# A change to a kernel

A Trainium2 kernel in raw Bass. Each change is traced through the code before it is run; then its result is given, and at the end why.

## The inputs

The reference program's inputs, by name, type and shape:

~~~text
L0_attn_x: float32 [8, 512, 512]
L0_attn_W: float32 [512, 512]
L0_attn_target_W: float32 [512, 512]
L0_attn_delta_W: float32 [512, 512]
L0_ffn_W_syn: float32 [2048, 512]
L0_ffn_b_syn: float32 [2048]
L0_ffn_W_out: float32 [512, 2048]
L0_ffn_b_out: float32 [512]
L0_ffn_gamma: float32 [512]
L0_ffn_beta: float32 [512]
~~~

## The kernel

This version passes the check below.

~~~python
import concourse.bass as bass
from concourse import mybir
from contextlib import ExitStack
FP32 = mybir.dt.float32
FP16 = mybir.dt.float16
I32 = mybir.dt.int32
ALU = mybir.AluOpType
ACT = mybir.ActivationFunctionType
AX = mybir.AxisListType.X
P = 128
TOK, D, N = 4096, 512, 2048
TILES = TOK // P
PAIRS = TILES // 2
KD = D // P
KN = N // P
QB = 4
HALF = N // 2
NZ = 256
BANK = 512
TOPK = max(1, int(N * (1.0 - 0.9)))
LN_EPS = 1e-5
H_LIMIT = 16384.0
X_SCALE = 512.0
U_SCALE = X_SCALE * X_SCALE
VAR_EPS = LN_EPS * X_SCALE * X_SCALE
ROUNDS = 5
SPREAD = 1.2965
MIDDLE = TOPK - 4.5
SIGN_MID = 2 * MIDDLE - N
SLOPE = 0.9 / (2 * N * 0.1755)
DAMP = 0.4
GATE = 8.5
T_MIN = 1e-18
LOWEST = -3.0e38
L_SEL, L_MM3, L_LN2, L_OUT = 4, 5, 6, 7
A_LN1, A_MM1 = 2, 3
FIRST, LAST = -A_MM1, TILES - 1 + L_OUT
ZS, XS, OS, CS = 6, 9, 3, ROUNDS
def live(t):
    return 0 <= t < TILES
def upto(t):
    return min(max(t + 1, 0), TILES)
def postln_kernel(nc, x, xT, wT, dwT, w_synT, b_syn, w_outT, b_out, gamma, beta, out):
    ctx = ExitStack()
    with ctx:
        def sb(name, shape, dt=FP32):
            return ctx.enter_context(nc.sbuf_tensor(name, shape, dt))
        def pb(name, shape, dt=FP32):
            return ctx.enter_context(nc.psum_tensor(name, shape, dt))
        def sem(name):
            return ctx.enter_context(nc.semaphore(name))
        def wait(eng, s, value):
            if value > 0:
                eng.wait_ge(s, value)
        t_syn = sb("t_syn", [P, KD, N], FP16)
        t_out = sb("t_out", [P, KN, D], FP16)
        weff = sb("weff", [P, KD, D])
        bias_z = sb("bias_z", [P, N])
        vecs = sb("vecs", [P, 3, D])
        bout_s, gamma_s, beta_s = vecs[:, 0, :], vecs[:, 1, :], vecs[:, 2, :]
        ones = sb("ones", [P, P])
        place = sb("place", [P, 8])
        cst = sb("cst", [P, 4])
        xT_sb = sb("xT_sb", [P, 2, KD, 2 * P])
        x1s = sb("x1s", [P, XS, D])
        x1b = sb("x1b", [P, 2, D])
        x1g = sb("x1g", [P, 2, D])
        xh = sb("xh", [P, 2, 2, D], FP16)
        xhT = sb("xhT", [P, 2, 2 * KD, P], FP16)
        z_sb = sb("z_sb", [P, ZS, N])
        w_sb = sb("w_sb", [P, N])
        hh = sb("hh", [P, 2, 2, N], FP16)
        hT = sb("hT", [P, 2, 2, KN, P], FP16)
        junk = sb("junk", [P, 2, N], FP16)
        junk_ln = sb("junk_ln", [P, 3, D], FP16)
        y_sb = sb("y_sb", [P, 2, D])
        sums = sb("sums", [P, 2, 2])
        nmean = sb("nmean", [P, 2, 2])
        ss = sb("ss", [P, 2, 3])
        var = sb("var", [P, 2, 3])
        rs = sb("rs", [P, 2, 3])
        b3 = sb("b3", [P, 2])
        t_col = sb("t_col", [P, CS])
        ng = sb("ng", [P, CS])
        dev = sb("dev", [P, 2, CS])
        signs = sb("signs", [P, CS])
        tmp = sb("tmp", [P, 8, CS])
        start = sb("start", [P, 4])
        m8 = sb("m8", [P, 2, 8])
        pick = sb("pick", [P, 2, 8])
        thr = sb("thr", [P, 2])
        hit = sb("hit", [P, 2])
        ok = sb("ok", [P, 2])
        flag = sb("flag", [1, 1], I32)
        psyn = sb("psyn", [P, KD])
        nsyn = sb("nsyn", [P, 1])
        pout = sb("pout", [P, KD])
        wsum = sb("wsum", [P, KD])
        wmean = sb("wmean", [P, KD])
        part = sb("part", [P, 3])
        part_out = sb("part_out", [P, 1])
        sc = sb("sc", [P, 20])
        b_in = sb("b_in", [P, KN])
        b_sq = sb("b_sq", [P, KN])
        z_ps = pb("z_ps", [P, 2, HALF])
        u_ps = pb("u_ps", [P, BANK])
        o_ps = [pb(f"o_ps{k}", [P, BANK]) for k in range(OS)]
        neg = hT[:, 0, 0, :, :].rearrange("p k t -> p (k t)")
        syn_in = [z_sb[:, k, :] for k in range(KD)]
        out_in = [z_sb[:, KD + k, :] for k in range(2)] + \
                 [hh[:, k, :, :].rearrange("p h n -> p (h n)").bitcast(FP32) for k in range(2)]
        dw_in = w_sb[:, :].rearrange("p (k n) -> p k n", k=KD)
        ident = y_sb[:, 0, 0:P]
        x_loaded = [sem(f"x_loaded{j}") for j in range(2)]
        weff_loaded = sem("weff_loaded")
        syn_loaded = [sem(f"syn_loaded{k}") for k in range(KD)]
        out_loaded = [sem(f"out_loaded{k}") for k in range(KD)]
        vec_loaded = sem("vec_loaded")
        bsyn_loaded = sem("bsyn_loaded")
        b_loaded = sem("b_loaded")
        stored = [sem(f"stored{j}") for j in range(2)]
        pool_setup = sem("pool_setup")
        consts_made = sem("consts_made")
        weff_made = sem("weff_made")
        vecs_made = sem("vecs_made")
        abs_summed = sem("abs_summed")
        nnz_summed = sem("nnz_summed")
        part_summed = sem("part_summed")
        sums_ready = sem("sums_ready")
        scaled = sem("scaled")
        t_syn_made = sem("t_syn_made")
        t_out_made = sem("t_out_made")
        setup_step = sem("setup_step")
        b_norm2 = sem("b_norm2")
        b_norm = sem("b_norm")
        sigma_var = sem("sigma_var")
        sigma_step = sem("sigma_step")
        u_ready = sem("u_ready")
        sq_done = [sem(f"sq_done{k}") for k in range(3)]
        neg_means = sem("neg_means")
        ln_var = sem("ln_var")
        rs_ready = sem("rs_ready")
        b3_ready = sem("b3_ready")
        x1_ready = sem("x1_ready")
        x_hi = sem("x_hi")
        x_lo = sem("x_lo")
        xT_done = [sem(f"xT_done{j}") for j in range(2)]
        z_ready = sem("z_ready")
        z_evac = sem("z_evac")
        t_reset = sem("t_reset")
        counted = sem("counted")
        update_step = sem("update_step")
        updated = sem("updated")
        masked = sem("masked")
        max8_done = sem("max8_done")
        thr_made = sem("thr_made")
        selected = sem("selected")
        flag_ready = sem("flag_ready")
        flag_read = sem("flag_read")
        h_made = sem("h_made")
        h_hi = sem("h_hi")
        h_lo = sem("h_lo")
        hiT = [sem(f"hiT{j}") for j in range(2)]
        loT = [sem(f"loT{j}") for j in range(2)]
        x1b_made = sem("x1b_made")
        x1g_made = sem("x1g_made")
        m3_done = sem("m3_done")
        r_made = sem("r_made")
        centred = sem("centred")
        v_made = sem("v_made")
        y_ready = sem("y_ready")
        def ln_no(s):
            return s + A_LN1 + 1
        def mean_no(s):
            return s - L_LN2 + 1
        def counts_to(s):
            return sum(upto(s - r) for r in range(ROUNDS))
        block = ctx.enter_context(nc.Block())
        @block.sync
        def _(sp):
            xT_v = xT.rearrange("(k p) t -> p k t", p=P)
            out_v = out.rearrange("(t p) d -> p t d", p=P)
            syn_v = w_synT.rearrange("(k p) n -> p k n", p=P)
            outw_v = w_outT.rearrange("(k p) d -> p k d", p=P)
            def load(pair):
                j = pair % 2
                wait(sp, u_ready, 2 * pair - 2)
                sp.dma_start(xT_sb[:, j, :, :], xT_v[:, :, pair * 2 * P:(pair + 1) * 2 * P]).then_inc(x_loaded[j], 16)
            sp.dma_start(weff[:, :, :], wT.rearrange("(k p) n -> p k n", p=P)).then_inc(weff_loaded, 16)
            sp.dma_start(dw_in, dwT.rearrange("(k p) n -> p k n", p=P)).then_inc(weff_loaded, 16)
            load(0)
            for k in range(KD):
                sp.dma_start(syn_in[k], syn_v[:, k, :]).then_inc(syn_loaded[k], 16)
            sp.dma_start(b_in[:, :], b_syn.rearrange("(p a) -> p a", p=P)).then_inc(b_loaded, 16)
            sp.dma_start(bias_z[:, :], b_syn.rearrange("(a n) -> a n", a=1).broadcast_to([P, N]))\
                .then_inc(bsyn_loaded, 16)
            load(1)
            for k in range(KD):
                dst = out_in[k].rearrange("p (c d) -> p c d", d=D)
                sp.dma_start(dst, outw_v[:, QB * k:QB * (k + 1), :]).then_inc(out_loaded[k], 16)
            for k, src in enumerate((b_out, gamma, beta)):
                sp.dma_start(vecs[:, k, :], src.rearrange("(a n) -> a n", a=1).broadcast_to([P, D])).then_inc(vec_loaded, 16)
            def transpose_x(t):
                j = t % 2
                sp.wait_ge(x_hi, t + 1)
                sp.wait_ge(x_lo, t + 1)
                wait(sp, z_ready, 2 * t - 2)
                sp.dma_start_transpose(out=xhT[:, j, :, :], in_=xh[:, j, :, :].rearrange("p h d -> p (h d)"))\
                    .then_inc(xT_done[j], 16)
            def transpose_hi(t):
                j = t % 2
                sp.wait_ge(h_hi, t + 1)
                wait(sp, m3_done, t - 1)
                sp.dma_start_transpose(out=hT[:, j, 0, :, :], in_=hh[:, j, 0, :]).then_inc(hiT[j], 16)
            def transpose_lo(t):
                j = t % 2
                sp.wait_ge(h_lo, t + 1)
                wait(sp, m3_done, t - 1)
                sp.dma_start_transpose(out=hT[:, j, 1, :, :], in_=hh[:, j, 1, :]).then_inc(loT[j], 16)
            def store(t):
                j = t % 2
                sp.wait_ge(y_ready, t + 1)
                sp.dma_start(out_v[:, t:t + 1, :], y_sb[:, j:j + 1, :]).then_inc(stored[j], 16)
            for s in range(FIRST, LAST + 1):
                if live(s - L_MM3):
                    transpose_lo(s - L_MM3)
                if s % 2 and 2 <= (s + 5) // 2 < PAIRS:
                    load((s + 5) // 2)
                if live(s + A_LN1):
                    transpose_x(s + A_LN1)
                if live(s - L_OUT):
                    store(s - L_OUT)
                if live(s - L_SEL):
                    transpose_hi(s - L_SEL)
            for j in range(2):
                sp.wait_ge(stored[j], 16 * (TILES // 2))
        @block.gpsimd
        def _(pool):
            g = nc.gpsimd
            made = 0
            for ap, value in ((ident, 0.0), (ones[:, :], 1.0), (cst[:, 0:3], -0.5), (cst[:, 3:4], 0.5),
                              (sums[:, :, :], 0.0), (ss[:, :, :], 0.0), (nmean[:, :, :], 0.0), (t_col[:, :], 0.0),
                              (ng[:, :], 0.0), (dev[:, :, :], 0.0), (signs[:, :], 0.0)):
                g.memset(ap, value).then_inc(pool_setup, 1)
                made += 1
            for k in range(8):
                g.memset(place[:, k:k + 1], float(N - 2 * (TOPK - 1 - k))).then_inc(pool_setup, 1)
                made += 1
            pool.wait_ge(pool_setup, made)
            g.affine_select(out=ident, in_=ident, compare_op=ALU.not_equal, fill=1.0, base=0,
                            pattern=[[-1, P]], channel_multiplier=1).then_inc(consts_made, 1)
            pool.wait_ge(consts_made, 1)
            def bias_norm():
                pool.wait_ge(b_norm2, 1)
                g.tensor_tensor(sc[:, 3:4], sc[:, 16:17], cst[:, 3:4], ALU.pow).then_inc(b_norm, 1)
            def scale_vecs():
                pool.wait_ge(vec_loaded, 48)
                g.tensor_scalar(vecs[:, :, :], vecs[:, :, :], X_SCALE, None, ALU.mult).then_inc(vecs_made, 1)
            def sigma():
                pool.wait_ge(sigma_var, 1)
                g.tensor_tensor(start[:, 0:1], sc[:, 14:15], cst[:, 3:4], ALU.pow).then_inc(sigma_step, 1)
                pool.wait_ge(sigma_step, 1)
                g.tensor_scalar(start[:, 1:2], start[:, 0:1], SPREAD, sc[:, 18:19], ALU.mult, ALU.add).then_inc(sigma_step, 1)
                g.tensor_scalar(start[:, 2:3], start[:, 0:1], -SLOPE, None, ALU.mult).then_inc(sigma_step, 1)
                pool.wait_ge(sigma_step, 3)
            def means(s):
                j, d, e = s % 2, s - L_LN2, s - L_OUT
                wait(pool, r_made, upto(d))
                wait(pool, v_made, upto(e))
                wait(pool, sq_done[1], upto(d - 2))
                wait(pool, sq_done[2], upto(e - 2))
                g.tensor_scalar(nmean[:, j, :], sums[:, j, :], -1.0 / D, None, ALU.mult).then_inc(neg_means, 1)
            def scales(s):
                j, a, d, e = s % 2, s + A_LN1, s - L_LN2, s - L_OUT
                wait(pool, sq_done[0], upto(a))
                wait(pool, sq_done[1], upto(d))
                wait(pool, sq_done[2], upto(e))
                g.tensor_scalar(var[:, j, :], ss[:, j, :], 1.0 / D, VAR_EPS, ALU.mult, ALU.add).then_inc(ln_var, 1)
                pool.wait_ge(ln_var, ln_no(s))
                g.tensor_tensor(rs[:, j, :], var[:, j, :], cst[:, 0:3], ALU.pow).then_inc(rs_ready, 1)
                if live(e):
                    pool.wait_ge(rs_ready, ln_no(s))
                    g.tensor_tensor(b3[:, j:j + 1], nmean[:, j, 1:2], rs[:, j, 2:3], ALU.mult).then_inc(b3_ready, 1)
            def add_bout(t):
                pool.wait_ge(x1_ready, t + 1)
                wait(pool, r_made, t - 1)
                g.tensor_tensor(x1b[:, t % 2, :], x1s[:, t % XS, :], bout_s, ALU.add).then_inc(x1b_made, 1)
            def add_beta(t):
                wait(pool, v_made, t - 1)
                g.tensor_tensor(x1g[:, t % 2, :], x1s[:, t % XS, :], beta_s, ALU.add).then_inc(x1g_made, 1)
            steps_made = [0]
            def step(ins):
                steps_made[0] += 1
                ins.then_inc(update_step, 1)
                return steps_made[0]
            def update(s):
                new, old = dev[:, s % 2, :], dev[:, (s + 1) % 2, :]
                q = [tmp[:, k, :] for k in range(8)]
                pool.wait_ge(counted, counts_to(s - 1))
                wait(pool, selected, upto(s - L_SEL - 1))
                made_dev = step(g.tensor_scalar(new, signs[:, :], SIGN_MID, None, ALU.add))
                pool.wait_ge(update_step, made_dev)
                crossed = step(g.tensor_tensor(q[0], new, old, ALU.mult))
                squared = step(g.tensor_tensor(q[1], new, new, ALU.mult))
                pool.wait_ge(update_step, crossed)
                damp = step(g.tensor_scalar(q[2], q[0], 0.0, -DAMP, ALU.is_lt, ALU.mult))
                pool.wait_ge(update_step, squared)
                far = step(g.tensor_scalar(q[3], q[1], GATE ** 2, None, ALU.is_gt))
                pool.wait_ge(update_step, damp)
                less = step(g.tensor_tensor(q[4], q[2], ng[:, :], ALU.mult))
                pool.wait_ge(update_step, far)
                moved = step(g.tensor_tensor(q[5], q[3], new, ALU.mult))
                pool.wait_ge(update_step, less)
                slope = step(g.tensor_tensor(ng[:, :], ng[:, :], q[4], ALU.add))
                pool.wait_ge(update_step, max(slope, moved))
                by = step(g.tensor_tensor(q[6], q[5], ng[:, :], ALU.mult))
                pool.wait_ge(update_step, by)
                at = step(g.tensor_tensor(q[7], t_col[:, :], q[6], ALU.add))
                pool.wait_ge(update_step, at)
                g.tensor_scalar(t_col[:, :], q[7], T_MIN, None, ALU.max).then_inc(updated, 1)
                pool.wait_ge(updated, s)
            def reset(t):
                c = t % CS
                step(g.tensor_copy(t_col[:, c:c + 1], start[:, 1:2]))
                step(g.tensor_copy(ng[:, c:c + 1], start[:, 2:3]))
                last = step(g.memset(dev[:, t % 2, c:c + 1], 0.0))
                pool.wait_ge(update_step, last)
            for s in range(FIRST, LAST + 1):
                if s == -1:
                    bias_norm()
                if s == 0:
                    sigma()
                if 1 <= s <= TILES + ROUNDS - 2:
                    update(s)
                if live(s):
                    reset(s)
                if live(s + A_LN1) or live(s - L_LN2) or live(s - L_OUT):
                    scales(s)
                l, d = s + 1 - L_MM3, s + 1 - L_LN2
                if s == 2:
                    scale_vecs()
                if live(s - L_SEL):
                    pool.wait_ge(h_made, s - L_SEL + 1)
                if live(l):
                    if l == 0:
                        pool.wait_ge(vecs_made, 1)
                    add_bout(l)
                if live(d):
                    add_beta(d)
                if live(d) or live(d - 1):
                    means(s + 1)
        @block.scalar
        def _(act):
            a_ = nc.scalar
            for k in range(KD):
                act.wait_ge(syn_loaded[k], 16)
                wait(act, abs_summed, k - 1)
                a_.activation(junk[:, k % 2, :], syn_in[k], ACT.Abs, accum_out=psyn[:, k:k + 1]).then_inc(abs_summed, 1)
            def sum_out(k):
                act.wait_ge(out_loaded[k], 16)
                act.wait_ge(nnz_summed, 1)
                act.wait_ge(abs_summed, KD + k - 1)
                a_.activation(junk[:, k % 2, :], out_in[k], ACT.Abs, accum_out=pout[:, k:k + 1]).then_inc(abs_summed, 1)
            def sum_nnz():
                act.wait_ge(t_syn_made, KD)
                act.wait_ge(abs_summed, KD)
                a_.activation(junk[:, 0, 0:KD * NZ].rearrange("p (k n) -> p k n", k=KD), t_syn[:, :, 0:NZ], ACT.Square,
                              accum_out=nsyn[:, :]).then_inc(nnz_summed, 1)
            def square1(s, t):
                act.wait_ge(u_ready, t + 1)
                wait(act, ln_var, ln_no(s - 2))
                wait(act, sq_done[0], t)
                a_.activation(junk_ln[:, 0, :], u_ps[:, :], ACT.Square, scale=1.0 / X_SCALE,
                              accum_out=ss[:, s % 2, 0:1]).then_inc(sq_done[0], 1)
            def square2(s, t):
                act.wait_ge(neg_means, mean_no(s))
                act.wait_ge(r_made, t + 1)
                wait(act, ln_var, ln_no(s - 2))
                wait(act, sq_done[1], t)
                a_.activation(junk_ln[:, 1, :], o_ps[t % OS][:, :], ACT.Square, bias=nmean[:, s % 2, 0:1],
                              accum_out=ss[:, s % 2, 1:2]).then_inc(sq_done[1], 1)
            def square3(s, t):
                act.wait_ge(neg_means, mean_no(s))
                act.wait_ge(v_made, t + 1)
                wait(act, ln_var, ln_no(s - 2))
                wait(act, sq_done[2], t)
                a_.activation(junk_ln[:, 2, :], o_ps[t % OS][:, :], ACT.Square, bias=nmean[:, s % 2, 1:2],
                              accum_out=ss[:, s % 2, 2:3]).then_inc(sq_done[2], 1)
            done = [0]
            def count(t, r):
                if r == 0:
                    act.wait_ge(z_evac, 2 * t + 2)
                    wait(act, updated, t)
                    bias = start[:, 1:2]
                else:
                    act.wait_ge(updated, t + r)
                    bias = t_col[:, t % CS:t % CS + 1]
                if t == 0 and r == 0:
                    act.wait_ge(sigma_step, 3)
                    act.wait_ge(abs_summed, 2 * KD)
                wait(act, counted, done[0] - 1)
                a_.activation(junk[:, done[0] % 2, :], z_sb[:, t % ZS, :], ACT.Sign, bias=bias,
                              scale=-1.0, accum_out=signs[:, t % CS:t % CS + 1]).then_inc(counted, 1)
                done[0] += 1
            def ln1_out(s, t):
                act.wait_ge(rs_ready, ln_no(s))
                wait(act, x1g_made, t - XS + 1)
                a_.activation(x1s[:, t % XS, :], u_ps[:, :], ACT.Copy, scale=rs[:, s % 2, 0:1]).then_inc(x1_ready, 1)
            def hi_x(t):
                act.wait_ge(x1_ready, t + 1)
                wait(act, xT_done[t % 2], 16 * (t // 2))
                a_.activation(xh[:, t % 2, 0, :], x1s[:, t % XS, :], ACT.Copy).then_inc(x_hi, 1)
            def ln3_out(s, t):
                act.wait_ge(b3_ready, t + 1)
                wait(act, stored[t % 2], 16 * (t // 2))
                a_.activation(y_sb[:, t % 2, :], o_ps[t % OS][:, :], ACT.Identity, bias=b3[:, s % 2:s % 2 + 1],
                              scale=rs[:, s % 2, 2:3]).then_inc(y_ready, 1)
            def hi_h(t):
                act.wait_ge(h_made, t + 1)
                wait(act, h_lo, t - 1)
                wait(act, hiT[t % 2], 16 * (t // 2))
                a_.activation(hh[:, t % 2, 0, :], z_sb[:, t % ZS, :], ACT.Copy).then_inc(h_hi, 1)
            for s in range(FIRST, LAST + 1):
                m, f, n = s, s - L_SEL, s + 1
                if live(f):
                    count(f, 4)
                if live(s - 3):
                    count(s - 3, 3)
                if live(s + A_LN1):
                    ln1_out(s, s + A_LN1)
                    hi_x(s + A_LN1)
                if live(s - L_OUT):
                    ln3_out(s, s - L_OUT)
                if live(s - 2):
                    count(s - 2, 2)
                if live(s - 1):
                    count(s - 1, 1)
                if live(f):
                    hi_h(f)
                if s == -1:
                    sum_nnz()
                if s in (-1, 0):
                    sum_out(2 * s + 2)
                    sum_out(2 * s + 3)
                if live(m):
                    count(m, 0)
                if live(n + A_LN1):
                    square1(n, n + A_LN1)
                if live(n - L_LN2):
                    square2(n, n - L_LN2)
                if live(n - L_OUT):
                    square3(n, n - L_OUT)
        @block.vector
        def _(dve):
            v = nc.vector
            nstep = [0]
            def link(ins):
                nstep[0] += 1
                ins.then_inc(setup_step, 1)
                dve.wait_ge(setup_step, nstep[0])
            def ternary(dst, src, hi, lo, done, k):
                wait(dve, done, k)
                part_neg = neg[:, 0:src.shape[-1]]
                link(v.tensor_scalar(part_neg, src, lo, None, ALU.is_lt))
                v.scalar_tensor_tensor(dst, src, hi, part_neg, ALU.is_gt, ALU.subtract).then_inc(done, 1)
            def first_weights():
                dve.wait_ge(weff_loaded, 32)
                link(v.tensor_tensor(weff[:, :, :], weff[:, :, :], dw_in, ALU.add))
                dve.wait_ge(consts_made, 1)
                for k in range(KD):
                    at = weff[:, k, k * P:(k + 1) * P]
                    v.tensor_tensor(at, at, ident, ALU.add).then_inc(setup_step, 1)
                nstep[0] += KD
                dve.wait_ge(setup_step, nstep[0])
                for k in range(KD):
                    v.tensor_scalar(weff[:, k, :], weff[:, k, :], U_SCALE, None, ALU.mult, ALU.add,
                                    accum_out=wsum[:, k:k + 1]).then_inc(setup_step, 1)
                nstep[0] += KD
                dve.wait_ge(setup_step, nstep[0])
                link(v.tensor_scalar(wmean[:, :], wsum[:, :], -1.0 / D, None, ALU.mult))
                for k in range(KD):
                    v.tensor_scalar(weff[:, k, :], weff[:, k, :], wmean[:, k:k + 1], None, ALU.add).then_inc(weff_made, 1)
            def first_sums():
                dve.wait_ge(b_loaded, 16)
                v.tensor_reduce(part[:, 1:2], b_in[:, :], AX, ALU.add).then_inc(setup_step, 1)
                nstep[0] += 1
                link(v.tensor_tensor(b_sq[:, :], b_in[:, :], b_in[:, :], ALU.mult))
                link(v.tensor_reduce(part[:, 2:3], b_sq[:, :], AX, ALU.add))
                dve.wait_ge(abs_summed, KD)
                v.tensor_reduce(part[:, 0:1], psyn[:, :], AX, ALU.add).then_inc(part_summed, 1)
                dve.wait_ge(sums_ready, 1)
                link(v.tensor_scalar(sc[:, 0:1], o_ps[0][:, 0:1], 1.0 / (N * D), None, ALU.mult))
                link(v.tensor_scalar(sc[:, 1:2], sc[:, 0:1], 1e-8, 0.5, ALU.add, ALU.mult))
                link(v.tensor_scalar(sc[:, 2:3], sc[:, 1:2], -1.0, None, ALU.mult))
                v.tensor_copy(sc[:, 16:17], o_ps[0][:, 2:3]).then_inc(b_norm2, 1)
                link(v.tensor_scalar(sc[:, 17:18], o_ps[0][:, 1:2], 1.0 / N, None, ALU.mult))
            def scaling():
                dve.wait_ge(b_norm, 1)
                link(v.scalar_tensor_tensor(sc[:, 4:5], sc[:, 0:1], float(D), sc[:, 3:4], ALU.mult, ALU.add))
                link(v.tensor_scalar(sc[:, 4:5], sc[:, 4:5], 1e-20, None, ALU.max))
                link(v.tensor_scalar(sc[:, 5:6].bitcast(I32), sc[:, 4:5].bitcast(I32), 0x7F800000, None,
                                     ALU.bitwise_and))
                link(v.reciprocal(sc[:, 6:7], sc[:, 5:6]))
                link(v.tensor_scalar(sc[:, 6:7], sc[:, 6:7], H_LIMIT, None, ALU.mult))
                link(v.tensor_scalar(sc[:, 7:8], sc[:, 0:1], sc[:, 6:7], 1.0 / X_SCALE, ALU.mult, ALU.mult))
                dve.wait_ge(bsyn_loaded, 16)
                link(v.tensor_scalar(bias_z[:, :], bias_z[:, :], sc[:, 6:7], None, ALU.mult))
            def spread():
                link(v.tensor_scalar(sc[:, 18:19], sc[:, 17:18], sc[:, 6:7], None, ALU.mult))
                link(v.tensor_scalar(sc[:, 12:13], sc[:, 16:17], sc[:, 6:7], 1.0 / N, ALU.mult, ALU.mult))
                link(v.tensor_scalar(sc[:, 13:14], sc[:, 18:19], sc[:, 18:19], None, ALU.mult))
                link(v.scalar_tensor_tensor(sc[:, 12:13], sc[:, 12:13], sc[:, 6:7], sc[:, 13:14], ALU.mult, ALU.subtract))
                link(v.tensor_scalar(sc[:, 12:13], sc[:, 12:13], 0.0, None, ALU.max))
                link(v.tensor_scalar(sc[:, 13:14], sc[:, 7:8], sc[:, 7:8], X_SCALE * X_SCALE / NZ, ALU.mult, ALU.mult))
                dve.wait_ge(sums_ready, 2)
                v.scalar_tensor_tensor(sc[:, 14:15], o_ps[1][:, 0:1], sc[:, 13:14], sc[:, 12:13], ALU.mult, ALU.add)\
                    .then_inc(sigma_var, 1)
            def out_part():
                dve.wait_ge(abs_summed, 2 * KD)
                v.tensor_reduce(part_out[:, :], pout[:, :], AX, ALU.add).then_inc(part_summed, 1)
            def out_scale():
                dve.wait_ge(sums_ready, 3)
                link(v.tensor_scalar(sc[:, 8:9], o_ps[2][:, 0:1], 1.0 / (N * D), None, ALU.mult))
                link(v.tensor_scalar(sc[:, 9:10], sc[:, 8:9], 1e-8, 0.5, ALU.add, ALU.mult))
                link(v.tensor_scalar(sc[:, 10:11], sc[:, 9:10], -1.0, None, ALU.mult))
                link(v.tensor_scalar(sc[:, 11:12], sc[:, 5:6], sc[:, 8:9], X_SCALE / H_LIMIT, ALU.mult, ALU.mult))
            def out_weights(k):
                ternary(t_out[:, QB * k:QB * (k + 1), :].rearrange("p c d -> p (c d)"), out_in[k],
                        sc[:, 9:10], sc[:, 10:11], t_out_made, k)
            def lo_h(t):
                j = t % 2
                dve.wait_ge(h_hi, t + 1)
                wait(dve, loT[j], 16 * (t // 2))
                v.tensor_tensor(hh[:, j, 1, :], z_sb[:, t % ZS, :], hh[:, j, 0, :], ALU.subtract).then_inc(h_lo, 1)
            def below(t):
                dve.wait_ge(updated, t + ROUNDS - 1)
                wait(dve, max8_done, t)
                z = z_sb[:, t % ZS, :]
                v.scalar_tensor_tensor(w_sb[:, :], z, t_col[:, t % CS:t % CS + 1], z, ALU.is_le, ALU.mult)\
                    .then_inc(masked, 1)
            def top8(t):
                dve.wait_ge(masked, t + 1)
                v.max(out=m8[:, t % 2, :], in_=w_sb[:, :]).then_inc(max8_done, 1)
            def select(t):
                j, c = t % 2, t % CS
                dve.wait_ge(max8_done, t + 1)
                dve.wait_ge(counted, counts_to(t + L_SEL - 1) + 1)
                v.tensor_scalar(pick[:, j, :], place[:, :], signs[:, c:c + 1], None, ALU.is_equal, ALU.add,
                                accum_out=hit[:, j:j + 1]).then_inc(thr_made, 1)
                dve.wait_ge(thr_made, 2 * t + 1)
                v.scalar_tensor_tensor(ok[:, j:j + 1], m8[:, j, 0:1], t_col[:, c:c + 1], hit[:, j:j + 1],
                                       ALU.is_lt, ALU.mult).then_inc(selected, 1)
                v.scalar_tensor_tensor(pick[:, j, :], place[:, :], signs[:, c:c + 1], m8[:, j, :],
                                       ALU.is_equal, ALU.mult, accum_out=thr[:, j:j + 1]).then_inc(thr_made, 1)
            def evac(t, c):
                dve.wait_ge(z_ready, 2 * t + c + 1)
                if c == 0:
                    wait(dve, h_lo, t - ZS + 1)
                v.scalar_tensor_tensor(z_sb[:, t % ZS, c * HALF:(c + 1) * HALF], z_ps[:, c, :], sc[:, 7:8],
                                       bias_z[:, c * HALF:(c + 1) * HALF], ALU.mult, ALU.add).then_inc(z_evac, 1)
            def lo_x(t):
                j = t % 2
                dve.wait_ge(x_hi, t + 1)
                wait(dve, xT_done[j], 16 * (t // 2))
                v.tensor_tensor(xh[:, j, 1, :], x1s[:, t % XS, :], xh[:, j, 0, :], ALU.subtract).then_inc(x_lo, 1)
            def general(t):
                j = t % 2
                dve.wait_ge(flag_ready, t + 1)
                v.tensor_copy(flag[:, :], z_ps[0:1, 0, 0:1]).then_inc(flag_read, 1)
                dve.wait_ge(flag_read, t + 1)
                good = dve.value_load(flag[0:1, 0:1], min_val=0, max_val=P)
                with dve.If(good != P):
                    v.tensor_copy(w_sb[:, :], z_sb[:, t % ZS, :])
                    dve.drain()
                    full, last = divmod(TOPK - 1, 8)
                    with dve.Fori(0, full):
                        v.max(out=m8[:, j, :], in_=w_sb[:, :])
                        dve.drain()
                        v.match_replace(out=w_sb[:, :], in_to_replace=m8[:, j, :], in_values=w_sb[:, :],
                                        imm_value=LOWEST)
                        dve.drain()
                    v.max(out=m8[:, j, :], in_=w_sb[:, :])
                    dve.drain()
                    v.tensor_scalar(thr[:, j:j + 1], m8[:, j, last:last + 1], 0.0, None, ALU.max)
                    dve.drain()
            def hidden(t):
                dve.wait_ge(thr_made, 2 * t + 2)
                z = z_sb[:, t % ZS, :]
                v.scalar_tensor_tensor(z, z, thr[:, t % 2:t % 2 + 1], z, ALU.is_ge, ALU.mult).then_inc(h_made, 1)
            def centre(s, t):
                dve.wait_ge(rs_ready, ln_no(s))
                v.scalar_tensor_tensor(o_ps[t % OS][:, :], o_ps[t % OS][:, :], nmean[:, s % 2, 0:1], gamma_s,
                                       ALU.add, ALU.mult).then_inc(centred, 1)
            def add_v(s, t):
                dve.wait_ge(centred, t + 1)
                dve.wait_ge(x1g_made, t + 1)
                wait(dve, neg_means, mean_no(s - 1))
                v.scalar_tensor_tensor(o_ps[t % OS][:, :], o_ps[t % OS][:, :], rs[:, s % 2, 1:2], x1g[:, t % 2, :],
                                       ALU.mult, ALU.add, accum_out=sums[:, (s + 1) % 2, 1:2]).then_inc(v_made, 1)
            def add_r(s, t):
                dve.wait_ge(m3_done, t + 1)
                dve.wait_ge(x1b_made, t + 1)
                wait(dve, neg_means, mean_no(s - 1))
                v.scalar_tensor_tensor(o_ps[t % OS][:, :], o_ps[t % OS][:, :], sc[:, 11:12], x1b[:, t % 2, :],
                                       ALU.mult, ALU.add, accum_out=sums[:, (s + 1) % 2, 0:1]).then_inc(r_made, 1)
            first_weights()
            first_sums()
            for c in range(2):
                for k in range(KD):
                    ternary(t_syn[:, k, c * HALF:(c + 1) * HALF], syn_in[k][:, c * HALF:(c + 1) * HALF],
                            sc[:, 1:2], sc[:, 2:3], t_syn_made, c * KD + k)
                lo_x(c)
            scaling()
            for s in range(FIRST, LAST + 1):
                m, f, l, d = s, s - L_SEL, s - L_MM3, s - L_LN2
                if live(l):
                    lo_h(l)
                if live(m):
                    evac(m, 0)
                    evac(m, 1)
                if s == 0:
                    spread()
                    out_part()
                if live(f):
                    below(f)
                    top8(f)
                    select(f)
                if live(s + A_LN1) and s >= 0:
                    lo_x(s + A_LN1)
                if s == 1:
                    out_scale()
                    out_weights(0)
                    out_weights(1)
                if s in (2, 3):
                    out_weights(s)
                if live(f):
                    general(f)
                    hidden(f)
                if live(d):
                    centre(s, d)
                    add_v(s, d)
                if live(l):
                    add_r(s, l)
        @block.tensor
        def _(pe):
            mm = nc.tensor.matmul
            def mm1(t):
                j = (t // 2) % 2
                pe.wait_ge(x_loaded[j], 16 * (t // 4 + 1))
                wait(pe, x1_ready, t)
                for k in range(KD):
                    last = mm(u_ps[:, :], xT_sb[:, j, k, (t % 2) * P:(t % 2 + 1) * P], weff[:, k, :],
                              start=k == 0, stop=k == KD - 1)
                last.then_inc(u_ready, 1)
            def mm2(t, c):
                j = t % 2
                if c == 0:
                    pe.wait_ge(xT_done[j], 16 * (t // 2 + 1))
                    wait(pe, flag_read, t - L_SEL)
                wait(pe, z_evac, 2 * t + c - 1)
                for k in range(KD):
                    for h in range(2):
                        for b in range(HALF // BANK):
                            n0 = c * HALF + b * BANK
                            last = mm(z_ps[:, c, b * BANK:(b + 1) * BANK], xhT[:, j, h * KD + k, :],
                                      t_syn[:, k, n0:n0 + BANK], start=k == 0 and h == 0,
                                      stop=k == KD - 1 and h == 1)
                last.then_inc(z_ready, 1)
            def mm3_hi(t):
                j = t % 2
                pe.wait_ge(hiT[j], 16 * (t // 2 + 1))
                wait(pe, y_ready, t - OS + 1)
                for c in range(KN):
                    mm(o_ps[t % OS][:, :], hT[:, j, 0, c, :], t_out[:, c, :], start=c == 0, stop=False)
            def mm3_lo(t):
                j = t % 2
                pe.wait_ge(loT[j], 16 * (t // 2 + 1))
                for c in range(KN):
                    last = mm(o_ps[t % OS][:, :], hT[:, j, 1, c, :], t_out[:, c, :], start=False, stop=c == KN - 1)
                last.then_inc(m3_done, 1)
            def flags(s, t):
                pe.wait_ge(selected, t + 1)
                pe.wait_ge(z_evac, 2 * upto(s))
                wait(pe, flag_read, t)
                mm(z_ps[0:1, 0, 0:1], ones[:, 0:1], ok[:, t % 2:t % 2 + 1], start=True, stop=True).then_inc(flag_ready, 1)
            def total(dst, src, made, count):
                pe.wait_ge(made, count)
                mm(dst, ones[:, :], src, start=True, stop=True).then_inc(sums_ready, 1)
            pe.wait_ge(consts_made, 1)
            pe.wait_ge(weff_made, KD)
            for s in range(FIRST, LAST + 1):
                f, l, n = s - L_SEL, s - L_MM3, s + 1
                if live(l):
                    if l == 0:
                        pe.wait_ge(t_out_made, KD)
                    mm3_hi(l)
                    mm3_lo(l)
                if live(f):
                    flags(s, f)
                if live(s + A_MM1):
                    mm1(s + A_MM1)
                if live(n):
                    if n == 0:
                        pe.wait_ge(t_syn_made, KD)
                    mm2(n, 0)
                    if n == 0:
                        pe.wait_ge(t_syn_made, 2 * KD)
                    mm2(n, 1)
                if s == FIRST:
                    total(o_ps[0][:, 0:3], part[:, :], part_summed, 1)
                if n == 0:
                    total(o_ps[1][:, 0:1], nsyn[:, :], nnz_summed, 1)
                if n == 1:
                    total(o_ps[2][:, 0:1], part_out[:, :], part_summed, 2)
_INS = ["x", "xT", "wT", "dwT", "w_synT", "b_syn", "w_outT", "b_out", "gamma", "beta"]
def kernel(L0_attn_x, L0_attn_W, L0_attn_target_W, L0_attn_delta_W, L0_ffn_W_syn, L0_ffn_b_syn, L0_ffn_W_out,
           L0_ffn_b_out, L0_ffn_gamma, L0_ffn_beta):
    import numpy as np
    import concourse.bacc as bacc
    from concourse.bass_utils import run_bass_kernel_spmd
    x = np.asarray(L0_attn_x)
    shape = x.shape
    x = x.reshape(TOK, D)
    host = {"x": x, "xT": x.T, "wT": np.asarray(L0_attn_W).T, "dwT": np.asarray(L0_attn_delta_W).T,
            "w_synT": np.asarray(L0_ffn_W_syn).T, "b_syn": np.asarray(L0_ffn_b_syn),
            "w_outT": np.asarray(L0_ffn_W_out).T, "b_out": np.asarray(L0_ffn_b_out),
            "gamma": np.asarray(L0_ffn_gamma), "beta": np.asarray(L0_ffn_beta)}
    nc = bacc.Bacc("TRN2", target_bir_lowering=False, num_devices=1)
    arrays, args = {}, []
    for name in _INS:
        a = np.ascontiguousarray(host[name])
        arrays[f"in_{name}"] = a
        args.append(nc.dram_tensor(f"in_{name}", a.shape, mybir.dt.from_np(a.dtype), kind="ExternalInput").ap())
    args.append(nc.dram_tensor("out_y", (TOK, D), FP32, kind="ExternalOutput").ap())
    postln_kernel(nc, *args)
    r = run_bass_kernel_spmd(nc, [arrays], core_ids=[0])
    return r.results[0]["out_y"].reshape(shape)
~~~

## The check

Each version is built for the chip and then run in the instruction-level simulator with its race detector on. The run must end, and the outputs must be finite and agree with the reference within bounds. A version can fail by a data race, a semaphore race, a deadlock, NaN or inf, wrong values, a read of memory that it has not written, or a refusal by the build. The simulator fills memory that was never written with NaN and refuses most reads of bytes that still belong to an earlier tile.

## Change 1, to the kernel above

~~~diff
--- before.py
+++ after.py
@@ -330,10 +330,12 @@
                     bias_norm()
                 if s == 0:
                     sigma()
-                if 1 <= s <= TILES + ROUNDS - 2:
+                if 1 <= s < TILES:
                     update(s)
                 if live(s):
                     reset(s)
+                if TILES <= s + 1 <= TILES + ROUNDS - 2:
+                    update(s + 1)
                 if live(s + A_LN1) or live(s - L_LN2) or live(s - L_OUT):
                     scales(s)
                 l, d = s + 1 - L_MM3, s + 1 - L_LN2
@@ -420,6 +422,13 @@
                 wait(act, h_lo, t - 1)
                 wait(act, hiT[t % 2], 16 * (t // 2))
                 a_.activation(hh[:, t % 2, 0, :], z_sb[:, t % ZS, :], ACT.Copy).then_inc(h_hi, 1)
+            def squares(s):
+                if live(s + A_LN1):
+                    square1(s, s + A_LN1)
+                if live(s - L_LN2):
+                    square2(s, s - L_LN2)
+                if live(s - L_OUT):
+                    square3(s, s - L_OUT)
             for s in range(FIRST, LAST + 1):
                 m, f, n = s, s - L_SEL, s + 1
                 if live(f):
@@ -429,12 +438,16 @@
                 if live(s + A_LN1):
                     ln1_out(s, s + A_LN1)
                     hi_x(s + A_LN1)
-                if live(s - L_OUT):
+                if live(s - L_OUT) and s < TILES:
                     ln3_out(s, s - L_OUT)
                 if live(s - 2):
                     count(s - 2, 2)
                 if live(s - 1):
                     count(s - 1, 1)
+                if s >= TILES:
+                    squares(s)
+                    if live(s - L_OUT):
+                        ln3_out(s, s - L_OUT)
                 if live(f):
                     hi_h(f)
                 if s == -1:
@@ -444,12 +457,8 @@
                     sum_out(2 * s + 3)
                 if live(m):
                     count(m, 0)
-                if live(n + A_LN1):
-                    square1(n, n + A_LN1)
-                if live(n - L_LN2):
-                    square2(n, n - L_LN2)
-                if live(n - L_OUT):
-                    square3(n, n - L_OUT)
+                if n < TILES:
+                    squares(n)
         @block.vector
         def _(dve):
             v = nc.vector
@@ -611,7 +620,7 @@
                             sc[:, 1:2], sc[:, 2:3], t_syn_made, c * KD + k)
                 lo_x(c)
             scaling()
-            for s in range(FIRST, LAST + 1):
+            for s in range(FIRST, TILES):
                 m, f, l, d = s, s - L_SEL, s - L_MM3, s - L_LN2
                 if live(l):
                     lo_h(l)
@@ -641,6 +650,22 @@
                     add_v(s, d)
                 if live(l):
                     add_r(s, l)
+            for s in range(TILES, LAST + 1):
+                f, l, d = s - L_SEL, s - L_MM3, s - L_LN2
+                if live(f):
+                    below(f)
+                if live(l):
+                    lo_h(l)
+                if live(f):
+                    top8(f)
+                    select(f)
+                    general(f)
+                    hidden(f)
+                if live(d):
+                    centre(s, d)
+                    add_v(s, d)
+                if live(l):
+                    add_r(s, l)
         @block.tensor
         def _(pe):
             mm = nc.tensor.matmul
@@ -690,12 +715,14 @@
             pe.wait_ge(weff_made, KD)
             for s in range(FIRST, LAST + 1):
                 f, l, n = s - L_SEL, s - L_MM3, s + 1
+                if live(f) and s >= TILES:
+                    flags(s, f)
                 if live(l):
                     if l == 0:
                         pe.wait_ge(t_out_made, KD)
                     mm3_hi(l)
                     mm3_lo(l)
-                if live(f):
+                if live(f) and s < TILES:
                     flags(s, f)
                 if live(s + A_MM1):
                     mm1(s + A_MM1)
~~~

### Trace

1. The diff, hunk by hunk.
   - Pool: `update(s)` is limited to `1 <= s < TILES`. After `reset(s)`, and before `scales(s)`, there is a new `update(s + 1)` for `TILES <= s + 1 <= 35`. It touches signs, tmp, dev, ng, t_col, and the semaphores `counted`, `selected`, `update_step`, `updated`.
   - ACT: a helper `squares(s)` holds square1, square2 and square3 (junk_ln, ss, sq_done).
   - ACT: `ln3_out` stays early for `s < TILES`. For later s, `squares(s)` and then `ln3_out` follow the counts.
   - ACT: the trailing squares become `if n < TILES: squares(n)`.
   - DVE: the loop is split at TILES. In the tail, below precedes lo_h, and evac, lo_x and the weight setup are gone.
   - PE: `flags` comes before mm3 when `s >= TILES`.

2. Constants: TILES = 32, FIRST = -3, LAST = 38. `counts_to(s)` sums upto(s - r) for r = 0..4. Thus counts_to(0) = 1, counts_to(15) = 16+15+14+13+12 = 70, counts_to(30) = 31+30+29+28+27 = 145 and counts_to(31) = 32+31+30+29+28 = 150.

3. Pool schedule by hand. At s = 1, update(1) waits for `counted` 1, as before. At s = 16, update(16) waits for 70, and `s + 1` = 17 fails the new test. The new branch first fires at s = 31. There the order is update(31), reset(31), update(32), scales(31), and then add_bout, add_beta and means(32). At s = 32, 33, 34 it is update(33), (34), (35), each before its scales. Each update from 1 to 35 occurs once, so the final `pool.wait_ge(updated, s)` still matches its number.

4. Does update(32) overwrite anything still in use? Its write to column 31%5 = 1 follows reset(31), whose last step is waited for. Its wait is `pool.wait_ge(counted, counts_to(s - 1))` with argument 32, so `counted` must reach 150. It also waits for `selected` upto(27) = 28. These waits cover the readers of t_col for the preceding round. No early overwrite is visible, so the remaining question is whether both values can arrive while Pool stands there.

5. `selected` first. DVE at s = 31 runs lo_h(26), evac(31), below(27), top8(27), select(27), and only later centre(31, 25), which needs rs_ready. below(27) waits for `updated` 31, supplied by update(31). select(27) waits for counts_to(30)+1 = 146, which count(27, 4) provides. `selected` can reach 28 without scales(31). That half closes.

6. `counted` next. ACT has completed 145 counts before its s = 31 trip. In that trip the order is count(27, 4) → 146 and count(28, 3) → 147. ln1_out needs tile 33, which is not live. Next comes `if live(s - L_OUT) and s < TILES: ln3_out(s, s - L_OUT)`: 24 is live and 31 < 32, so ln3_out(31, 24) is issued here. Only afterwards come count(29, 2) → 148, count(30, 1) → 149 and count(31, 0) → 150.

7. Can ln3_out(31, 24) proceed? It begins with `act.wait_ge(b3_ready, t + 1)`, i.e. 25. The only increment of `b3_ready` is in `scales`, under `if live(e)` with e = s - L_OUT. scales(7) gives 1, scales(30) gives 24 and scales(31) gives 25. On Pool, scales(31) now stands behind update(32). The Trainium skill states that the ScalarE queue is strict FIFO, and each engine has its own instruction stream, so ACT cannot take count(29, 2) past the waiting ln3_out.

8. The cycle therefore reads: Pool update(32) waits for `counted` ≥ 150; the value stops at 147; ACT is held at ln3_out(31, 24) for `b3_ready` ≥ 25; the value stops at 24; the increment to 25 is queued on Pool after update(32). Could a moved ln3_out break it? The late placement applies only for s ≥ 32, so the s = 31 trip keeps the early one. In the previous order, scales(31) preceded update(32), which was issued at s = 32. Nothing else increments either semaphore.

9. Remaining ACT places. squares(32) leaves the end of trip 31 and enters trip 32 after its counts. square2(32, 27) waits for `neg_means` mean_no(32) = 29, made by means(32) at Pool s = 31. scales(32) waits for it, but update(33) comes before that and needs only the counts of trip 32, which precede squares(32) on ACT. In this tail ln3_out follows the counts, so the step 7 cycle does not recur there. junk_ln and ss keep their waits on sq_done and ln_var.

10. DVE tail: below(28) waits for `updated` 32 and precedes lo_h(27), which needs h_hi 28. below writes w_sb while lo_h reads z_sb and hh, so the swap shares no destination. The dropped evac and lo_x are not live after s = 31. PE tail: flags(32, 28) waits for `selected` 29, `z_evac` 64 and `flag_read` 28. It writes z_ps while mm3 uses o_ps, separate tensors. select(28) needs `counted` 151, given by count(28, 4), which is first in ACT trip 32. add_r(31, 26), which supplies later squares, does not need flags(32, 28). These places close.

11. Before s = 31 the executed order on every engine is unchanged, so no new race precedes the stop. The cycle in step 8 depends on fixed queue orders and semaphore totals, not on timing, and is expected on every schedule. The forecast is a hang around s = 31, with Pool in update(32) and ACT in ln3_out(31, 24).

Verdict before the run: it deadlocks (chance of passing: 2 in 100).

### Result

The version deadlocked.

~~~text
DeadlockException: Deadlock detected!
simulate(): machine quiescent with 6 timeline(s) still parked — deadlock:
  Core 0: PL waits for ACT, ACT waits for PL.
  The program has branches, so an instruction said to be still to come may never run.
  Core 0: PL is stuck at I-1861 (EventSemaphore, just before kernel.py:301): counted (Sem148) is 147 and must be >= 150. ACT I-3323 (Activation, kernel.py:404) would add 1, but comes 3 instructions after I-3319, where ACT is stuck; 12 more instructions would add to it.
  Core 0: ACT is stuck at I-3319 (EventSemaphore, just before kernel.py:418): b3_ready (Sem139) is 24 and must be >= 25. PL I-1890 (TensorTensor, kernel.py:283) would add 1, but comes 16 instructions after I-1861, where PL is stuck; 7 more instructions would add to it.
  Core 0: PE is stuck at I-8128 (EventSemaphore, just before kernel.py:710): selected (Sem154) is 28 and must be >= 29. DVE I-5481 (TensorScalarPtr, kernel.py:560) would add 1, but comes 12 instructions after I-5460, where DVE is stuck; 3 more instructions would add to it.
  Core 0: DVE is stuck at I-5460 (TensorScalarPtr, kernel.py:601): rs_ready (Sem138) is 33 and must be >= 34. PL I-1888 (TensorTensor, kernel.py:280) would add 1, but comes 15 instructions after I-1861, where PL is stuck; 7 more instructions would add to it.
  Core 0: SP is stuck at I-430 (DMACopy, kernel.py:223): y_ready (Sem170) is 24 and must be >= 25. ACT I-3320 (Activation, kernel.py:418) would add 1, but comes 1 instruction after I-3319, where ACT is stuck; 7 more instructions would add to it.
~~~

## Trying a fix

Step 8 found this: `counted` 147 of 150 parks Pool in update(32), and `b3_ready` 24 of 25 parks ACT in ln3_out(31, 24). The other three engines wait downstream. Trip 31 must issue ln3_out after count(31, 0), which keeps every moved update ahead of scales.

~~~diff
--- before.py
+++ after.py
@@ -439,5 +439,5 @@
                     ln1_out(s, s + A_LN1)
                     hi_x(s + A_LN1)
-                if live(s - L_OUT) and s < TILES:
+                if live(s - L_OUT) and s < TILES - 1:
                     ln3_out(s, s - L_OUT)
                 if live(s - 2):
@@ -458,4 +458,6 @@
                 if live(m):
                     count(m, 0)
+                if s == TILES - 1:
+                    ln3_out(s, s - L_OUT)
                 if n < TILES:
                     squares(n)
~~~

All five counts of trip 31 now precede ln3_out(31, 24), so `counted` reaches 150, update(32) ends and scales(31) raises `b3_ready` to 25. The new risk is hi_h(27) ahead of it, but `h_made` 28 needs select(27) and flags(31, 27), neither of which needs scales(31). mm3_hi(27) still waits for `y_ready` 25. In later trips the counts already come first. A hidden race in the reordered tail remains possible but looks unlikely. Chance of passing: 91 in 100.

The patched version passed the check.

The pass confirms the cycle of step 8, and the patch cures it: ACT issues the counts that Pool awaits before it waits for `b3_ready` 25. All the moved updates stay ahead of their `scales`. Trip 31 gives up the early `ln3_out`, now behind `hi_h(27)` and `count(31, 0)`. Placing only `update(32)` after `scales(31)` on Pool would be another place to mend. The patched version was not run on a chip.

## Why change 1 failed

The queue orders in the code decide: two in-order engines deadlock when each stands at a wait whose missing increment the other has queued behind the wait at which it stands. Before the change, Pool issued `scales(31)` a trip ahead of `update(32)`, so the early `ln3_out` could proceed. The Trainium skill's debugging page lists unsatisfiable semaphore waits as a cause of kernel hangs, so the kernel would be expected to hang on a chip too (not run).

The trace in hindsight. The forecast was right, and steps 6 to 8 decided it.

Step 9 holds false details. "square2(32, 27)" is `square2(32, 26)`, because 32 - 6 = 26. "mean_no(32) = 29" is 32 - 6 + 1 = 27. Its claim that update(33) "needs only the counts of trip 32" is also false: `wait(pool, selected, upto(s - L_SEL - 1))` asks for `selected` 29 as well. None of these touches the cycle found.

The patched version's pass settles, for the check, the doubt that was raised with the patch about the reordered tail, since the reordered ACT, DVE and PE tails remain in it.

To carry over. When a step that waits is moved earlier on one engine, recount its semaphore target against the other engines' order in every trip that the move touches, and check that no wait ahead of the needed increments depends on work now queued behind the moved step.
